# A change to a kernel

A Trainium2 kernel in raw Bass. Each change is traced through the code before it is run; then its result is given, and at the end why.

## The inputs

From the reference program:

~~~python
kernel_name = 'mk_lm_tower_d1_tok_ids512_r4_48e948'
~~~

The reference program's inputs, by name, type and shape:

~~~text
x: int32 [16, 512]
L0_tok_emb_table: float32 [16, 89]
L0_tok_proj_w: float32 [528, 39]
L0_tok_proj_b: float32 [39]
L0_attn_W_qkv: float32 [128, 384]
L0_attn_b_qkv: float32 [384]
L0_attn_W_out: float32 [128, 128]
L0_attn_b_out: float32 [128]
L0_ffn_router_w: float32 [128, 8]
L0_ffn_router_b: float32 [8]
L0_ffn_Wi: float32 [8, 128, 512]
L0_ffn_Wh: float32 [8, 128, 512]
L0_ffn_b: float32 [8, 512]
L0_ffn_Wo: float32 [8, 128, 128]
L0_ffn_bo: float32 [8, 128]
~~~

## The kernel

This version passes the check below. Parts that the changes do not touch are left out, as marked.

~~~python
import concourse.bass as bass
from concourse import mybir
from contextlib import ExitStack
def lm_tower_kernel(nc, x_ids, frame_ids, emb_table, proj_w, proj_b, w_qkv, b_qkv, w_out, b_out,
                    router_w, router_b, wi, wh, b_lstm, wo, bo,
                    dft, vocab_col, vocab_rows, frame_rows, ident_dram, head_ones, band, parity, expert_m8, out):
    f32, f16, bf16, i32 = mybir.dt.float32, mybir.dt.float16, mybir.dt.bfloat16, mybir.dt.int32
    u16 = mybir.dt.uint16
    ALU = mybir.AluOpType
    ACT = mybir.ActivationFunctionType
    X = mybir.AxisListType.X
    P = 128
    STEPS, SEQ = x_ids.shape
    VOCAB, D_EMB = 16, 89
    D = w_out.shape[0]
    D_ENC = D - D_EMB
    NFFT, NFREQ = dft.shape[0], dft.shape[2]
    NFR = SEQ // NFFT + 1
    HEADS, DH = 8, 16
    NW = 64
    TF = SEQ - NW
    CH = TF // NW
    PAD = 8
    QB = 16
    KB = QB + 2 * PAD
    NBLK = TF // QB
    HB = NBLK // 2
    E = wi.shape[0]
    K = 2
    TILES = SEQ // P
    EPS = 1e-5
    W_SCALE, V_SCALE = 2.0 ** 6, 2.0 ** 8
    UNSCALE = 1.0 / (W_SCALE * V_SCALE)
    I, F, G, O = 0, 1, 2, 3
    ORDER = (I, G, F, O)
    HI, LO = 0, 1
    NG = 4
    Q_SCALE = 2.0 ** 4
    SP_AT = dict(ids=-8, qbd=1, vz=5, rows=25, wrow=28)
    PE_AT = dict(emb=-5, xT=-2, qkv=-1, summary=2, window=4, feature=10, values=15, proj=16, projT=17, x2T=20,
                 logits=21, maskT=25)
    ACT_AT = dict(h=-5, xT=-2, qkv=-1, split=0, summary=4, window=7, pr_hi=11, feature=12, proj=16, x2T=20,
                  choice=22, maskT=25)
    DVE_AT = dict(onehot=-6, moments=-4, xn=-3, pw=0, q_lo=0, kv_lo=1, v_win=2, w_max=3, s_max=5, s_sub=6, w_sum=7,
                  w_out=8, s_sum=9, s_norm=10, f_max=11, p_lo=12, p_T=13, f_sum=14, f_part=14, attn=15,
                  moments2=18, xn2=19, x_lo=21, choice1=22, choice2=22, weights=23)
    EARLY = 8
    MASKS_AT = 26
    YT_AT, YBACK_AT, YADD_AT = 5, 6, 7
    WT0 = 64
    XM_AT = 30
    ENC0 = 32
    ctx = ExitStack()
    with ctx:
        def sb(name, shape, dt=f32):
            return ctx.enter_context(nc.sbuf_tensor(name, shape, dt))
        def pb(name, shape, dt=f32):
            return ctx.enter_context(nc.psum_tensor(name, shape, dt))
        def sem(name):
            return ctx.enter_context(nc.semaphore(name))
        wi_sb = sb("wi_sb", [P, E, 2, 4 * P], f16)
        wh_sb = sb("wh_sb", [P, E, 2, 4 * P], f16)
        wo_sb = sb("wo_sb", [P, E, P])
        bias_sb = sb("bias_sb", [P, E, 4])
        C = sb("C", [P, E, K * SEQ])
        Hs = sb("Hs", [P, E, 2, K * SEQ], f16)
        tmp = sb("tmp", [P, 7, K * SEQ])
# ... lines 68 to 75 left out
        table = sb("table", [ENC0 + NFR, D])
# ... lines 77 to 82 left out
        xn = sb("xn", [P, TILES, D])
# ... lines 84 to 86 left out
        kf = sb("kf", [P, TF + 2 * PAD])
# ... lines 88 to 90 left out
        ids = prod[0:VOCAB, :].bitcast(i32)
        ew = sb("ew", [P, NW * (CH + 1)])
        red = sb("red", [P, NW])
# ... lines 94 to 135 left out
        mhalf = sb("mhalf", [P, TILES])
        gates = pb("gates", [P, 2, K * SEQ])
        yp = pb("yp", [P, SEQ])
        FB = pb("FB", [P, SEQ])
        FA = pb("FA", [P, 2, SEQ])
        stage = C[:, :, :]
        wi_st, wh_st = stage[:, 0:4, :], stage[:, 4:8, :]
        def gate_at(gate, e):
            return {I: e % 2, G: 2 + e % 2, F: 4, O: 5 + e % 2}[gate]
        TANH_C = gate_at(F, 0)
        NBJ = STEPS * NFR
        fid = tmp[0:NFFT, 2, 512:512 + NBJ].bitcast(i32)
        diag_flat = diag[:, :, :, :].rearrange("p j g d -> p (j g d)")
        diag16 = diag_flat.bitcast(f16).rearrange("p (j m v) -> p j m v", j=NBLK, v=2)
        onehot64 = diag_flat.bitcast(f16)[0:NFFT, 2 * VOCAB * NBJ:3 * VOCAB * NBJ]
        mag = diag_flat[0:NFREQ, 0:VOCAB * NBJ]
        dft_sb = tmp[0:NFFT, 2, 0:2 * NFREQ]
        dft16 = tmp[0:NFFT, 2, 256:256 + 2 * NFREQ].bitcast(f16).rearrange("n (v f) -> n v f", v=2)
        vrow = tmp[0:NFFT, 2, 128:128 + VOCAB]
        pw_sb = tmp[0:NFREQ, 3, 0:VOCAB * D_ENC]
        pbias = tmp[0:D_ENC, 3, 900:901]
        encT = tmp[0:D_ENC, 3, 640:640 + NBJ]
        encA = tmp[:, 3, 800:800 + D_ENC]
        encB = tmp[0:NBJ - P, 3, 848:848 + D_ENC]
        SC = 384
        NSC = VOCAB * NBJ // SC
        sq = tmp[0:NFREQ, 0:2, 0:SC]
        enc_dram = nc.dram_tensor("enc_scratch", (NBJ, D_ENC), f32, kind="Internal").ap()
        mask_dram = nc.dram_tensor("mask_scratch", (STEPS, K * E, SEQ), f16, kind="Internal").ap()
        mw_dram = nc.dram_tensor("mw_scratch", (STEPS, E, SEQ), f32, kind="Internal").ap()
        s_wi_load = sem("s_wi_load")
        s_wh_load = sem("s_wh_load")
        s_wo_load = sem("s_wo_load")
        s_const = sem("s_const")
        s_stft_in = sem("s_stft_in")
        s_zero = sem("s_zero")
        s_whi = sem("s_whi")
        s_wlo = sem("s_wlo")
        s_prep = sem("s_prep")
        s_oh64 = sem("s_oh64")
        s_dft_hi = sem("s_dft_hi")
        s_dft_lo = sem("s_dft_lo")
        s_dft = sem("s_dft")
        s_sq = sem("s_sq")
        s_msq = sem("s_msq")
# ... lines 181 to 211 left out
        S = {n: sem("f_" + n) for n in names.split()}
        def is_zero(b):
            return isinstance(b, int) and b == 0
        def is_one(b):
            return isinstance(b, int) and b == 1
        def run_front(front, t, s):
            if s == 0 and t == 0:
                for u in range(-EARLY, 0):
                    front(u, 1)
            if s + 1 < STEPS:
                front(t, s + 1)
            if s + 2 < STEPS and t >= NG * E - EARLY:
                front(t - NG * E, s + 2)
        def run_steps(step):
            for s in range(STEPS):
                step(s, s % 2, s == 0, s == STEPS - 1)
        def gates_to(s, e, g):
            if s == 0:
                return e * (NG - 1) + (g + 1 if g < 2 else NG - 1)
            return E * (NG - 1) + ((s - 1) * E + e) * NG + g + 1
        def row(ap):
            return ap.rearrange("(a n) -> a n", a=1)
        def col(ap):
            return ap.rearrange("(n a) -> n a", a=1)
# ... lines 236 to 243 left out
        block = ctx.enter_context(nc.Block())
        @block.sync
        def _(sp):
            def load(dst, src, s):
                sp.dma_start(dst, src).then_inc(s, 16)
            load(fid, frame_ids, s_stft_in)
            load(dft_sb, dft.rearrange("n c f -> n (c f)"), s_stft_in)
            load(vrow, vocab_rows, s_stft_in)
            load(pw_sb.rearrange("f (v o) -> f v o", v=VOCAB), proj_w.rearrange("(f v) o -> f v o", v=VOCAB), s_stft_in)
            load(pbias, proj_b.rearrange("(n a) -> n a", a=1), s_stft_in)
            for dst, src in consts:
                load(dst, src, s_const)
            load(wi_st.rearrange("p a (b n) -> p (a b) n", b=2), wi.rearrange("e i n -> i e n"), s_wi_load)
            load(wh_st.rearrange("p a (b n) -> p (a b) n", b=2), wh.rearrange("e i n -> i e n"), s_wh_load)
            load(wo_sb[:, :, :], wo.rearrange("e i n -> i e n"), s_wo_load)
            sp.wait_ge(s_enc_sb, 2)
            load(enc_dram[0:P, :], encA, s_enc_out)
            load(enc_dram[P:NBJ, :], encB, s_enc_out)
            sp.wait_ge(s_enc_out, 32)
            def front(t, b):
                if t == SP_AT["ids"]:
                    sp_ids(b)
                if t == SP_AT["qbd"]:
                    sp.wait_ge(S["qlo"], b + 1)
                    if not is_zero(b):
                        sp.wait_ge(S["O"], b)
                    for g in range(NG):
                        load(diag[32 * g:32 * g + 32, :, g, :],
                             pr[32 * g:32 * g + 32, :].rearrange("p (j d) -> p j d", j=NBLK), S["qbd"])
                if t == SP_AT["vz"]:
                    sp.wait_ge(S["vwin"], b + 1)
                    sp.wait_ge(S["S"], b + 1)
                    for g in range(NG):
                        load(diag[32 * g:32 * g + 32, :, g, :], vwj[32 * g:32 * g + 32, :, :], S["vz"])
                if t == SP_AT["rows"]:
                    sp.wait_ge(S["mrow"], b + 1)
                    sp.wait_ge(s_enc_out, 32)
                    load(mask_dram[bass.ds(b, 1), :, :].rearrange("a r t -> (a r) t"), mrow[:, :], S["mout"])
                if t == SP_AT["wrow"]:
                    sp.wait_ge(S["wT"], b + 1)
                    load(mw_dram[b, :, :], wT, S["wout"])
            def sp_ids(b):
                if not is_zero(b):
                    sp.wait_ge(S["onehot"], b)
                    sp.wait_ge(S["emb"], b)
                    sp.wait_ge(S["ef"], b)
                sp.wait_ge(s_enc_out, 32)
                load(ids, x_ids[bass.ds(b, 1), :].to_broadcast([VOCAB, SEQ]), S["ids"])
                load(table[ENC0:ENC0 + NFR, D_EMB:D],
                     enc_dram.rearrange("(b j) o -> b j o", j=NFR)[bass.ds(b, 1), :, :].rearrange("a j o -> (a j) o"),
                     S["enc"])
            def mask_in(s, e):
                if e == 0:
                    sp.wait_ge(S["mout"], (s + 1) * 16)
                if e >= 2 or not is_zero(s):
                    sp.wait_ge(s_xm, s * E + e - 1)
                sp.wait_ge(s_enc_out, 32)
                src = mask_dram[bass.ds(s, 1), :, :].rearrange("a (k e) t -> (a k) e t", k=K)[:, e, :]
                sp.dma_start(masks[:, e % 2, :, :], src.rearrange("(a k) t -> a k t", a=1)
                             .to_broadcast([P, K, SEQ])).then_inc(s_mask_in[e % 2], 16)
            def rows_in(s, e):
                if e == 0:
                    sp.wait_ge(S["mout"], (s + 1) * 16)
                    sp.wait_ge(S["wout"], (s + 1) * 16)
                n = s * E + e
                if n >= 2:
                    sp.wait_ge(s_z, n - 1)
                sp.dma_start(rowk1[:, e % 2, :], mask_dram[s, E + e:E + e + 1, :].to_broadcast([P, SEQ])) \
                    .then_inc(s_row_in[e % 2], 16)
                sp.dma_start(roww[:, e % 2, :], mw_dram[s, e:e + 1, :].to_broadcast([P, SEQ])) \
                    .then_inc(s_row_in[e % 2], 16)
            def store(s, par):
                sp.wait_ge(s_yadd, s + 1)
                sp.wait_ge(s_enc_out, 32)
                sp.dma_start(out[bass.ds(s, 1), :, :].rearrange("a (t p) d -> p (a t) d", p=P),
                             h2[:, par, :, :]).then_inc(s_out, 16)
            def step(s, par, first, last):
                for t in range(NG * E):
                    e, g = t // NG, t % NG
                    if t == 9 and not first:
                        store(s - 1, 1 - par)
                    run_front(front, t, s)
                    if g == 1 and e < E - 2:
                        mask_in(s, e + 2)
                    if t in (MASKS_AT, MASKS_AT + 1) and not last:
                        mask_in(s + 1, t - MASKS_AT)
                    if g == 3 and e < E - 1:
                        rows_in(s, e + 1)
                    elif g == 3 and not last:
                        rows_in(s + 1, 0)
            for t in range(-EARLY, NG * E):
                front(t, 0)
            mask_in(0, 0)
            mask_in(0, 1)
            rows_in(0, 0)
            run_steps(step)
            store(STEPS - 1, (STEPS - 1) % 2)
            sp.wait_ge(s_out, 16 * STEPS)
        @block.tensor
        def _(pe):
            mm = nc.tensor.matmul
            pe.wait_ge(s_stft_in, 80)
            pe.wait_ge(s_dft_lo, 1)
            for c in range(NSC):
                if c >= 2:
                    pe.wait_ge(s_sq, 2 * (c - 1))
                if c % 2 == 0:
                    pe.wait_ge(s_oh64, c // 2 + 1)
                for r in range(2):
                    for v in (HI, LO):
                        last = mm(gates[0:NFREQ, c % 2, r * SEQ:r * SEQ + SC], dft16[:, v, r * NFREQ:(r + 1) * NFREQ],
                                  onehot64[:, c * SC:(c + 1) * SC], start=(v == HI), stop=(v == LO))
                    last.then_inc(s_dft, 1)
            pe.wait_ge(s_mag, 1)
            for v in range(VOCAB):
                last = mm(FA[0:D_ENC, 0, 0:NBJ], pw_sb[:, v * D_ENC:(v + 1) * D_ENC], mag[:, v * NBJ:(v + 1) * NBJ],
                          start=(v == 0), stop=(v == VOCAB - 1))
            last.then_inc(s_encT, 1)
            pe.wait_ge(s_const, 16 * len(consts))
            pe.wait_ge(s_encT_sb, 1)
            for (c0, n, at) in ((0, P, 0), (P, NBJ - P, 64)):
                last = nc.tensor.transpose(FA[0:n, 1, at:at + D_ENC], encT[:, c0:c0 + n], ident[0:D_ENC, 0:D_ENC])
            last.then_inc(s_enc, 1)
            def front(t, b):
                b1 = b + 1
                if t == PE_AT["emb"]:
                    pe.wait_ge(S["onehot"], b1)
                    pe.wait_ge(S["enc"], 16 * b1)
                    if not is_zero(b):
                        pe.wait_ge(S["mrow"], b)
                        pe.wait_ge(S["wT"], b)
                    for i in range(TILES):
                        last = mm(FB[:, i * D:(i + 1) * D], rows[0:ENC0 + NFR, i * P:(i + 1) * P], table[:, :],
                                  start=True, stop=True)
                    last.then_inc(S["emb"], 1)
                if t == PE_AT["xT"]:
                    pe.wait_ge(S["xn"], b1)
                    pe.wait_ge(S["hsb"], b1)
                    for i in range(TILES):
                        last = nc.tensor.transpose(FB[:, i * P:(i + 1) * P], xn[:, i, :], ident[:, :])
                    last.then_inc(S["xnTp"], 1)
                if t == PE_AT["qkv"]:
                    pe.wait_ge(S["xnT"], b1)
                    for j, dst, s in ((0, FA[:, 0, :], "qp"), (1, FA[:, 1, :], "kp"), (2, FB[:, :], "vp")):
                        mm(dst, wqkv_sb[:, j * D:(j + 1) * D], xnT[:, :], start=True, stop=True).then_inc(S[s], 1)
                if t == PE_AT["summary"]:
                    pe.wait_ge(S["pw"], b1)
                    pe.wait_ge(S["v"], b1)
                    mm(FB[:, :], hones[:, :], prod[:, :], start=True, stop=True).then_inc(S["sw"], 1)
                if t == PE_AT["window"]:
                    pe.wait_ge(S["qbd"], 64 * b1)
# ... lines 395 to 406 left out
                if t == PE_AT["feature"]:
                    pe.wait_ge(S["pf"], b1)
                    mm(FB[:, 0:TF], hones[:, :], prod[:, 0:TF], start=True, stop=True).then_inc(S["sf"], 1)
                if t == PE_AT["values"]:
                    pe.wait_ge(S["prT"], b1)
# ... lines 412 to 463 left out
            def unit_y(s, e):
                pe.wait_ge(s_z, s * E + e + 1)
                mm(yp[:, :], wo_sb[:, e, :], z32[:, :], start=False, stop=(e == E - 1)).then_inc(s_y, 1)
            def y_bias(s):
                pe.wait_ge(S["wT"], s + 1)
                if s:
                    pe.wait_ge(s_yadd, s)
                mm(yp[:, :], bo_sb[WT0:WT0 + E, :], wT, start=True, stop=False).then_inc(S["ybo"], 1)
            def y_back(s):
                pe.wait_ge(s_yT, s + 1)
                for i in range(TILES):
                    last = nc.tensor.transpose(yp[:, i * P:(i + 1) * P], yT_sb[:, i * P:(i + 1) * P], ident[:, :])
                last.then_inc(s_yback, 1)
            def step(s, par, first, last):
                for t in range(NG * E):
                    e, g = t // NG, t % NG
                    if not first or ORDER[g] != F:
                        unit_gate(s, e, g, first)
                    if g == 0 and e == 2:
                        y_bias(s)
                    if g == 0 and e >= 2:
                        unit_y(s, e - 2)
                    elif g == 0 and not first:
                        unit_y(s - 1, e - 2 + E)
                    if t == YBACK_AT and not first:
                        y_back(s - 1)
                    run_front(front, t, s)
            pe.wait_ge(s_const, 16 * len(consts))
            pe.wait_ge(s_zero, 1)
            pe.wait_ge(s_prep, 3)
            for t in range(-EARLY, NG * E):
                front(t, 0)
            pe.wait_ge(s_wlo, 7)
            pe.wait_ge(s_wohalf, 1)
            run_steps(step)
            unit_y(STEPS - 1, E - 2)
            unit_y(STEPS - 1, E - 1)
            y_back(STEPS - 1)
        @block.scalar
        def _(act):
            A = nc.scalar.activation
            act.wait_ge(s_stft_in, 80)
            A(dft16[:, HI, :], dft_sb, ACT.Copy, scale=V_SCALE).then_inc(s_dft_hi, 1)
            for c in range(NSC):
                act.wait_ge(s_dft, 2 * c + 2)
                if c >= 1:
                    act.wait_ge(s_msq, c)
                for r in range(2):
                    A(sq[:, r, :], gates[0:NFREQ, c % 2, r * SEQ:r * SEQ + SC], ACT.Square,
                      scale=1.0 / V_SCALE).then_inc(s_sq, 1)
            act.wait_ge(s_msq, NSC)
            A(mag, mag, ACT.Sqrt).then_inc(s_mag, 1)
            def front(t, b):
                b1 = b + 1
                if t == ACT_AT["h"]:
                    act.wait_ge(S["emb"], b1)
                    if not is_zero(b):
                        act.wait_ge(S["h2"], b)
                    A(h_sb[:, :, :].rearrange("p t d -> p (t d)"), FB[:, :], ACT.Copy).then_inc(S["hsb"], 1)
                if t == ACT_AT["xT"]:
                    act.wait_ge(S["xnTp"], b1)
                    A(xnT[:, :], FB[:, :], ACT.Copy).then_inc(S["xnT"], 1)
                if t == ACT_AT["qkv"]:
                    act.wait_ge(s_prep, 3)
                    act.wait_ge(S["qp"], b1)
                    if not is_zero(b):
                        act.wait_ge(S["S"], b)
                    A(qT[:, :], FA[:, 0, :], ACT.Identity, bias=bqkv_sb[:, 0:1], scale=DH ** -0.5).then_inc(S["q"], 1)
                    act.wait_ge(S["q"], b1)
                    if not is_zero(b):
# ... lines 534 to 539 left out
                    A(kw[:, :], FA[:, 1, 0:NW], ACT.Identity, bias=bqkv_sb[:, 1:2])
                    A(kf[:, PAD:PAD + TF], FA[:, 1, NW:SEQ], ACT.Identity, bias=bqkv_sb[:, 1:2]).then_inc(S["k"], 1)
                    act.wait_ge(S["vp"], b1)
                    A(vw[:, :], FB[:, 0:NW], ACT.Identity, bias=bqkv_sb[:, 2:3])
                    A(vf[:, PAD:PAD + TF], FB[:, NW:SEQ], ACT.Identity, bias=bqkv_sb[:, 2:3]).then_inc(S["v"], 1)
                if t == ACT_AT["split"]:
                    if not is_zero(b):
                        act.wait_ge(S["mout"], 16 * b)
                    act.wait_ge(S["k"], b1)
                    A(khl[:, HI, :], kf[:, :], ACT.Copy, scale=Q_SCALE).then_inc(S["khi"], 1)
                    act.wait_ge(S["v"], b1)
                    A(vp16[:, :, HI], vf[:, :], ACT.Copy, scale=Q_SCALE).then_inc(S["vhi"], 1)
                if t == ACT_AT["summary"]:
                    act.wait_ge(S["dw"], b1)
                    A(ew[:, :], prod[:, :], ACT.Exp).then_inc(S["ew"], 1)
                if t == ACT_AT["window"]:
                    act.wait_ge(S["dS"], b1)
                    A(pr[:, :], pr[:, :], ACT.Exp, scale=1.0 / (Q_SCALE * Q_SCALE)).then_inc(S["eS"], 1)
                if t == ACT_AT["pr_hi"]:
                    act.wait_ge(S["pn"], b1)
                    A(pr16[:, :, HI], vwin[:, :], ACT.Copy, scale=V_SCALE).then_inc(S["phi"], 1)
                if t == ACT_AT["feature"]:
                    act.wait_ge(S["df"], b1)
                    A(ew[:, 0:TF], prod[:, 0:TF], ACT.Exp).then_inc(S["ef"], 1)
                if t == ACT_AT["proj"]:
                    act.wait_ge(S["projT"], b1)
# ... lines 566 to 573 left out
                if t == ACT_AT["maskT"]:
                    act.wait_ge(S["mwp"], b1)
                    if not is_zero(b):
                        act.wait_ge(S["mout"], 16 * b)
                    A(mrow[:, :], FB[0:K * E, :], ACT.Copy).then_inc(S["mrow"], 1)
                    if not is_zero(b):
                        act.wait_ge(S["wout"], 16 * b)
                        act.wait_ge(S["ybo"], b)
                    A(wT, FB[WT0:WT0 + E, :], ACT.Copy).then_inc(S["wT"], 1)
            def gate_tanh(s, e, g, first):
                gate = ORDER[g]
# ... lines 585 to 593 left out
                A(tmp[:, gate_at(gate, e), :], gates[:, (n - 1) % 2, :], ACT.Tanh, bias=bias_sb[:, e, gate:gate + 1],
                  scale=UNSCALE).then_inc(s_tanh, 1)
            def cell_tanh(s, e):
                act.wait_ge(s_c, s * E + e + 1)
                if s == 0 and e:
                    act.wait_ge(s_h, e)
                A(tmp[:, TANH_C, :], C[:, e, :], ACT.Tanh, scale=0.5).then_inc(s_tc, 1)
            def split_hi(s, e):
                act.wait_ge(s_h, s * E + e + 1)
                A(Hs[:, e, HI, :], tmp[:, gate_at(O, e), :], ACT.Copy, scale=V_SCALE).then_inc(s_hhi, 1)
            def y_out(s):
                act.wait_ge(s_y, (s + 1) * E)
                A(yT_sb, yp[:, :], ACT.Copy).then_inc(s_yT, 1)
            def step(s, par, first, last):
                for t in range(NG * E):
                    e, g = t // NG, t % NG
                    if not first or ORDER[g] != F:
                        gate_tanh(s, e, g, first)
                    if t == YT_AT and not first:
                        y_out(s - 1)
                    if g == 0 and e and not last:
                        split_hi(s, e - 1)
                    elif g == 0 and not e and not first:
                        split_hi(s - 1, E - 1)
                    if g == 3:
                        cell_tanh(s, e)
                    run_front(front, t, s)
            par_of = lambda b: PAR[0]
            PAR = [0]
            def split_w_hi(src, dst, f, s_load):
                    act.wait_ge(s_load, 16)
                    v = src.rearrange("p a (b n) -> p (a b) n", b=2)
                    for c0, c1, half in ((0, 2, 0.5), (2, 3, 1.0), (3, 4, 0.5)):
                        A(dst[:, :, HI, c0 * P:c1 * P], v[:, :, c0 * P:c1 * P], ACT.Copy,
                          scale=W_SCALE * f * half).then_inc(s_whi, 1)
            split_w_hi(wi_st, wi_sb, 1.0, s_wi_load)
            act.wait_ge(s_encT, 1)
            A(encT, FA[0:D_ENC, 0, 0:NBJ], ACT.Identity, bias=pbias).then_inc(s_encT_sb, 1)
            act.wait_ge(s_enc, 1)
            A(encA, FA[:, 1, 0:D_ENC], ACT.Copy).then_inc(s_enc_sb, 1)
            A(encB, FA[0:NBJ - P, 1, 64:64 + D_ENC], ACT.Copy).then_inc(s_enc_sb, 1)
            act.wait_ge(s_const, 16 * len(consts))
            split_w_hi(wh_st, wh_sb, 0.5, s_wh_load)
            for t in range(-EARLY, NG * E):
                front(t, 0)
            def step_p(s, par, first, last):
                PAR[0] = 1 - par
                step(s, par, first, last)
            run_steps(step_p)
            y_out(STEPS - 1)
        @block.vector
        def _(dve):
            V = nc.vector
            TT, TS, STT = V.tensor_tensor, V.tensor_scalar, V.scalar_tensor_tensor
            dve.wait_ge(s_stft_in, 80)
            NV = VOCAB // 3 + 1
            for v0 in range(0, VOCAB, NV):
                v1 = min(VOCAB, v0 + NV)
                TT(onehot64[:, v0 * NBJ:v1 * NBJ].rearrange("p (v n) -> p v n", n=NBJ),
                   fid.rearrange("p (a n) -> p a n", a=1).to_broadcast([NFFT, v1 - v0, NBJ]),
                   vrow[:, v0:v1].rearrange("p (v a) -> p v a", a=1).to_broadcast([NFFT, v1 - v0, NBJ]),
                   ALU.is_equal).then_inc(s_oh64, 1)
                if v0 == 0:
                    dve.wait_ge(s_dft_hi, 1)
                    STT(out=dft16[:, LO, :], in0=dft_sb, scalar=V_SCALE, in1=dft16[:, HI, :],
                        op0=ALU.mult, op1=ALU.subtract).then_inc(s_dft_lo, 1)
            dve.wait_ge(s_const, 16 * len(consts))
            V.tensor_copy(identb[:, :], ident[:, :]).then_inc(s_prep, 1)
            V.tensor_copy(bandb[:, :], band_sb[:, :]).then_inc(s_prep, 1)
            TS(bqkv_sb[:, 0:1], bqkv_sb[:, 0:1], DH ** -0.5, None, ALU.mult)
            TS(parq[:, :], par_sb[:, :], Q_SCALE * 2.0 ** 12, None, ALU.mult)
            TS(bias_sb[:, :, I:F + 1], bias_sb[:, :, I:F + 1], 0.5, None, ALU.mult)
            TS(bias_sb[:, :, O:O + 1], bias_sb[:, :, O:O + 1], 0.5, None, ALU.mult).then_inc(s_prep, 1)
            for c in range(NSC):
                dve.wait_ge(s_sq, 2 * c + 2)
                TT(mag[:, c * SC:(c + 1) * SC], sq[:, 0, :], sq[:, 1, :], ALU.add).then_inc(s_msq, 1)
            def split_w_lo(a, b):
                parts = [(src.rearrange("p a (b n) -> p (a b) n", b=2)[:, :, c0 * P:c1 * P],
                          dst[:, :, :, c0 * P:c1 * P], W_SCALE * f * half)
                         for src, dst, f in ((wi_st, wi_sb, 1.0), (wh_st, wh_sb, 0.5))
                         for c0, c1, half in ((0, 2, 0.5), (2, 3, 1.0), (3, 4, 0.5))]
                for n, (src, dst, scale) in list(enumerate(parts))[a:b]:
                    dve.wait_ge(s_whi, n + 1)
                    STT(out=dst[:, :, LO, :], in0=src, scalar=scale, in1=dst[:, :, HI, :],
                        op0=ALU.mult, op1=ALU.subtract).then_inc(s_wlo, 1)
            def wait(name, n):
                dve.wait_ge(S[name], n)
            def norm_stats(src, names):
                for i in range(TILES):
                    last = V.bn_stats(stats[:, i, :], src(i))
                last.then_inc(S[names[0]], 1)
                return last
            def c3(ap, n):
                return ap.rearrange("p (n c) -> p n c", n=n)
            def bc(ap, n, c):
                return ap.rearrange("p (n a) -> p n a", a=1).to_broadcast([P, n, c])
            def front(t, b, q):
                b1 = b + 1
                if t == DVE_AT["onehot"]:
                    wait("ids", 16 * b1)
                    if not is_zero(b):
                        wait("emb", b)
                    TS(rows[0:VOCAB, :], ids, vcol[:, 0:1], None, ALU.is_equal).then_inc(S["onehot"], 1)
                if t == DVE_AT["moments"]:
                    wait("hsb", b1)
# ... lines 699 to 704 left out
                    wait("bnag", b1)
                    TS(veps[:, :], mv[:, :, 1], EPS, None, ALU.add).then_inc(S["veps"], 1)
                for at, ready, src, dst in (("xn", "rstd", lambda i: h_sb[:, i, :], "xn"),
                                            ("xn2", "rstd2", lambda i: h2[:, q, i, :], "xn2")):
# ... lines 709 to 713 left out
                if t == DVE_AT["pw"]:
# ... lines 715 to 717 left out
                    TT(p3[:, :, 0], qT[:, 0:NW], kw[:, :], ALU.mult)
                    TT(p3[:, :, 1:CH + 1], bc(qT[:, 0:NW], NW, CH), c3(kf[:, PAD:PAD + TF], NW), ALU.mult).then_inc(S["pw"], 1)
                if t == DVE_AT["q_lo"]:
                    wait("qhi", b1)
# ... lines 722 to 839 left out
                M = lambda i: m4[:, i, :]
# ... lines 841 to 885 left out
            def masked_input(s, e, par, xfirst):
                dve.wait_ge(s_mask_in[e % 2], s * (16 * E // 2) + 16 * (e // 2 + 1))
                if e == 0:
                    dve.wait_ge(S["xlo"], s + 1)
                if not xfirst:
                    n = s * E + e - 2
                    dve.wait_ge(s_gate, gates_to(n // E, n % E, NG - 1))
                xv = xs[:, par, :, :].rearrange("p (a v) t -> p a v t", a=1).to_broadcast([P, K, 2, SEQ])
                mv_ = masks[:, e % 2, :, :].rearrange("p k (a t) -> p k a t", a=1).to_broadcast([P, K, 2, SEQ])
                TT(xm[:, e % 2, :, :, :], xv, mv_, ALU.mult).then_inc(s_xm, 1)
            def hidden(s, e):
                dve.wait_ge(s_tc, s * E + e + 1)
                dve.wait_ge(s_tanh, gates_to(s, e, 3))
                at = tmp[:, gate_at(O, e), :]
                STT(out=at, in0=at, scalar=1.0, in1=tmp[:, TANH_C, :],
                    op0=ALU.add, op1=ALU.mult).then_inc(s_h, 1)
            def hidden_lo(s, e):
                dve.wait_ge(s_hhi, s * E + e + 1)
                STT(out=Hs[:, e, LO, :], in0=tmp[:, gate_at(O, e), :], scalar=V_SCALE, in1=Hs[:, e, HI, :],
                    op0=ALU.mult, op1=ALU.subtract).then_inc(s_hlo, 1)
            def input_part(s, e, first):
                dve.wait_ge(s_tanh, gates_to(s, e, 1))
                at_i, at_g = tmp[:, gate_at(I, e), :], tmp[:, gate_at(G, e), :]
                if first:
                    STT(out=C[:, e, :], in0=at_i, scalar=1.0, in1=at_g,
                        op0=ALU.add, op1=ALU.mult).then_inc(s_c, 1)
                    return
                STT(out=at_i, in0=at_i, scalar=1.0, in1=at_g,
                    op0=ALU.add, op1=ALU.mult).then_inc(s_u, 1)
            def cell(s, e):
                dve.wait_ge(s_tanh, gates_to(s, e, 2))
                at_f = tmp[:, gate_at(F, e), :]
                STT(out=at_f, in0=at_f, scalar=1.0, in1=C[:, e, :],
                    op0=ALU.add, op1=ALU.mult).then_inc(s_v, 1)
                dve.wait_ge(s_v, s * E + e - E + 1)
                dve.wait_ge(s_u, s * E + e - E + 1)
                STT(out=C[:, e, :], in0=at_f, scalar=0.5, in1=tmp[:, gate_at(I, e), :],
                    op0=ALU.mult, op1=ALU.add).then_inc(s_c, 1)
            def chosen(s, e):
                n = s * E + e
                dve.wait_ge(s_row_in[e % 2], 32 * (s * (E // 2) + e // 2 + 1))
                if s < STEPS - 1:
                    dve.wait_ge(s_hlo, n + 1)
                else:
                    dve.wait_ge(s_h, n + 1)
                at = tmp[:, gate_at(O, e), :]
                V.copy_predicated(at[:, 0:SEQ], rowk1[:, e % 2, :].bitcast(u16), at[:, SEQ:2 * SEQ]).then_inc(s_sel, 1)
                if n:
                    dve.wait_ge(s_y, n)
                dve.wait_ge(s_sel, n + 1)
                TT(z32[:, :], at[:, 0:SEQ], roww[:, e % 2, :], ALU.mult).then_inc(s_z, 1)
            def add_y(s, par):
                dve.wait_ge(s_yback, s + 1)
                dve.wait_ge(S["h2"], s + 1)
                flat = h2[:, par, :, :].rearrange("p t d -> p (t d)")
                TT(flat, flat, yp[:, :], ALU.add).then_inc(s_yadd, 1)
            def step(s, par, first, last):
                for t in range(NG * E):
                    e, g = t // NG, t % NG
                    if g == 0 and e:
                        hidden(s, e - 1)
                    elif g == 0 and not first:
                        hidden(s - 1, E - 1)
                    if g == 1 and e < E - 1:
                        masked_input(s, e + 1, par, first and e == 0)
                    if g == 1 and e and not last:
                        hidden_lo(s, e - 1)
                    elif g == 1 and not e and not first:
                        hidden_lo(s - 1, E - 1)
                    if t == XM_AT and not last:
                        masked_input(s + 1, 0, 1 - par, False)
                    if g == 2 and e:
                        chosen(s, e - 1)
                    elif g == 2 and not first:
                        chosen(s - 1, E - 1)
                    if t == YADD_AT and not first:
                        add_y(s - 1, 1 - par)
                    run_front(lambda u, b: front(u, b, b % 2), t, s)
                    if g == 1:
                        input_part(s, e, first)
                    if g == 2 and not first:
                        cell(s, e)
            dve.wait_ge(s_zero, 1)
            for t in range(-EARLY, NG * E):
                front(t, 0, 0)
                if t == DVE_AT["moments"]:
                    split_w_lo(0, 4)
                if t == DVE_AT["w_max"]:
                    split_w_lo(4, 6)
                if t == DVE_AT["moments2"]:
                    dve.wait_ge(s_wo_load, 16)
                    TS(wo_sb[:, :, :], wo_sb[:, :, :], 0.5, None, ALU.mult).then_inc(s_wohalf, 1)
                    dve.wait_ge(s_wlo, 6)
                    V.memset(Hs[:, 0, 0, 0:2], 0.0).then_inc(s_wlo, 1)
            masked_input(0, 0, 0, True)
            run_steps(step)
            hidden(STEPS - 1, E - 1)
            chosen(STEPS - 1, E - 1)
            add_y(STEPS - 1, (STEPS - 1) % 2)
        @block.gpsimd
        def _(pool):
            G_ = nc.gpsimd
            G_.memset(kf[:, 0:PAD], 0.0)
            G_.memset(kf[:, PAD + TF:], 0.0)
            G_.memset(vf[:, 0:PAD], 0.0)
            G_.memset(vf[:, PAD + TF:], 0.0)
            G_.memset(mhalf[:, :], -0.5)
            pool.wait_ge(s_dft, 2 * NSC)
            pool.wait_ge(s_enc, 1)
            G_.memset(diag_flat, 0.0).then_inc(s_zero, 1)
            def front(t, b):
                b1 = b + 1
                for at, ve, rs in (("moments", "veps", "rstd"), ("moments2", "veps2", "rstd2")):
                    if t == DVE_AT[at]:
                        pool.wait_ge(S[ve], b1)
                        G_.tensor_tensor(rstd[:, :], veps[:, :], mhalf[:, :], ALU.pow).then_inc(S[rs], 1)
            def step(s, par, first, last):
                for t in range(NG * E):
                    run_front(front, t, s)
            pool.wait_ge(s_zero, 1)
            for t in range(-EARLY, NG * E):
                front(t, 0)
            run_steps(step)
def kernel(**inputs):
    import numpy as np
    import concourse.bacc as bacc
    from concourse import mybir as mb
    from concourse.bass_utils import run_bass_kernel_spmd as run
    ids = np.ascontiguousarray(inputs["x"])
    STEPS, SEQ = ids.shape
    NFFT, VOCAB, ENC0, D_EMB, D = 64, 16, 32, 89, 128
    NFR, NFREQ, P, DH, PAD, QB, E = SEQ // NFFT + 1, NFFT // 2 + 1, 128, 16, 8, 16, 8
    pos = np.arange(NFR)[None, :] * NFFT + np.arange(NFFT)[:, None] - NFFT // 2
    pos = np.abs(pos)
    pos = np.where(pos > SEQ - 1, 2 * (SEQ - 1) - pos, pos)
    frames = np.ascontiguousarray(ids[:, pos].transpose(1, 0, 2).reshape(NFFT, STEPS * NFR))
    n = np.arange(NFFT)
    window = 0.5 - 0.5 * np.cos(2.0 * np.pi * n / NFFT)
    ang = 2.0 * np.pi * np.outer(n, np.arange(NFREQ)) / NFFT
    dft = np.stack([window[:, None] * np.cos(ang), window[:, None] * np.sin(ang)], axis=1).astype(np.float32)
    frame_rows = np.zeros((ENC0 + NFR, SEQ), np.float32)
    frame_rows[ENC0 + np.arange(SEQ) * NFR // SEQ, np.arange(SEQ)] = 1.0
    table = np.zeros((ENC0 + NFR, D), np.float32)
    table[:VOCAB, :D_EMB] = inputs["L0_tok_emb_table"]
    head = np.arange(P) // DH
    q, key = np.arange(P) % QB, np.arange(QB + 2 * PAD)
    inside = (key[None, :] >= q[:, None]) & (key[None, :] <= q[:, None] + 2 * PAD)
    data = {
        "x_ids": ids, "frame_ids": frames, "emb_table_padded": table,
        "proj_w": inputs["L0_tok_proj_w"], "proj_b": inputs["L0_tok_proj_b"],
        "w_qkv": inputs["L0_attn_W_qkv"], "b_qkv": np.asarray(inputs["L0_attn_b_qkv"]).reshape(3, P).T,
        "w_out": inputs["L0_attn_W_out"], "b_out": inputs["L0_attn_b_out"],
        "router_w": inputs["L0_ffn_router_w"], "router_b": inputs["L0_ffn_router_b"],
        "wi": inputs["L0_ffn_Wi"], "wh": inputs["L0_ffn_Wh"], "b_lstm": np.asarray(inputs["L0_ffn_b"]).reshape(E, 4, P).transpose(2, 0, 1),
        "wo": inputs["L0_ffn_Wo"], "bo": inputs["L0_ffn_bo"],
        "dft": dft,
        "vocab_col": np.arange(VOCAB, dtype=np.float32)[:, None],
        "vocab_rows": np.tile(np.arange(VOCAB, dtype=np.float32), (NFFT, 1)),
        "frame_rows": frame_rows,
        "ident": np.eye(P, dtype=np.float32),
        "head_ones": (head[:, None] == head[None, :]).astype(np.float32),
        "band": np.where(inside, 0.0, -1.0e30).astype(np.float32),
        "parity": (np.stack([head % 2 == 0, head % 2 == 1], axis=1) * 2.0 ** -12).astype(np.float32),
        "expert_m8": np.tile(np.arange(E, dtype=np.float32) - E, (P, 1)),
    }
    nc = bacc.Bacc("TRN2", target_bir_lowering=False, num_devices=1)
    arrays, args = {}, []
    for name, a in data.items():
        a = np.ascontiguousarray(a)
        arrays["in_" + name] = a
        args.append(nc.dram_tensor("in_" + name, a.shape, mb.dt.from_np(a.dtype), kind="ExternalInput").ap())
    args.append(nc.dram_tensor("out_dram", (STEPS, SEQ, D), mb.dt.float32, kind="ExternalOutput").ap())
    lm_tower_kernel(nc, *args)
    r = run(nc, [arrays], core_ids=[0])
    return r.results[0]["out_dram"]
~~~

## The check

Each version is built for the chip and then run in the instruction-level simulator with its race detector on. The run must end, and the outputs must be finite and agree with the reference within bounds. A version can fail by a data race, a semaphore race, a deadlock, NaN or inf, wrong values, a read of memory that it has not written, or a refusal by the build. The simulator fills memory that was never written with NaN and refuses most reads of bytes that still belong to an earlier tile. The race detector takes semaphore waits and drains, with what follows from them, as order. Queue order serves between TensorE's matmuls and transposes, except in the row-tile case below; on another engine it does not order a compute instruction's write after an earlier compute instruction's read, whatever the distance. It also counts as data races, when nothing orders them, two engines on one PSUM bank and 32-partition quadrant, reads included; two matmuls from different row tiles of one tiling mode into one bank and quadrant; and two Pool instructions in which different Q7 cores both read or both write the same 16 partitions, the cores being counted from each operand's start partition. A wait on an engine's compute instruction covers its earlier compute instructions. Most reads of SBUF or PSUM bytes last written under another tensor's name are refused, padding included.

## Change 1, to the kernel above

~~~diff
--- before.py
+++ after.py
@@ -148,18 +148,21 @@
         diag_flat = diag[:, :, :, :].rearrange("p j g d -> p (j g d)")
         diag16 = diag_flat.bitcast(f16).rearrange("p (j m v) -> p j m v", j=NBLK, v=2)
         onehot64 = diag_flat.bitcast(f16)[0:NFFT, 2 * VOCAB * NBJ:3 * VOCAB * NBJ]
-        mag = diag_flat[0:NFREQ, 0:VOCAB * NBJ]
+        VH, GP = VOCAB // 2, 64
+        NP2 = GP + NFREQ
+        mag = diag_flat[0:NP2, 0:VH * NBJ]
         dft_sb = tmp[0:NFFT, 2, 0:2 * NFREQ]
-        dft16 = tmp[0:NFFT, 2, 256:256 + 2 * NFREQ].bitcast(f16).rearrange("n (v f) -> n v f", v=2)
+        dftz_flat = tmp[0:NFFT, 2, 660:660 + 2 * (NP2 + GP)]
+        dftz = dftz_flat.bitcast(f16).rearrange("n (v r f) -> n v r f", v=2, r=2)
         vrow = tmp[0:NFFT, 2, 128:128 + VOCAB]
-        pw_sb = tmp[0:NFREQ, 3, 0:VOCAB * D_ENC]
+        pw_sb = tmp[0:NP2, 3, 0:VH * D_ENC]
         pbias = tmp[0:D_ENC, 3, 900:901]
         encT = tmp[0:D_ENC, 3, 640:640 + NBJ]
         encA = tmp[:, 3, 800:800 + D_ENC]
         encB = tmp[0:NBJ - P, 3, 848:848 + D_ENC]
         SC = 384
-        NSC = VOCAB * NBJ // SC
-        sq = tmp[0:NFREQ, 0:2, 0:SC]
+        NSC = VH * NBJ // SC
+        sq = [tmp[0:NP2, 0:2, b * SEQ:b * SEQ + SC] for b in range(2)]
         enc_dram = nc.dram_tensor("enc_scratch", (NBJ, D_ENC), f32, kind="Internal").ap()
         mask_dram = nc.dram_tensor("mask_scratch", (STEPS, K * E, SEQ), f16, kind="Internal").ap()
         mw_dram = nc.dram_tensor("mw_scratch", (STEPS, E, SEQ), f32, kind="Internal").ap()
@@ -168,6 +171,10 @@
         s_wo_load = sem("s_wo_load")
         s_const = sem("s_const")
         s_stft_in = sem("s_stft_in")
+        s_dft_in = sem("s_dft_in")
+        s_pw_in = sem("s_pw_in")
+        s_pad = sem("s_pad")
+        s_dz = sem("s_dz")
         s_zero = sem("s_zero")
         s_whi = sem("s_whi")
         s_wlo = sem("s_wlo")
@@ -215,9 +222,6 @@
         def is_one(b):
             return isinstance(b, int) and b == 1
         def run_front(front, t, s):
-            if s == 0 and t == 0:
-                for u in range(-EARLY, 0):
-                    front(u, 1)
             if s + 1 < STEPS:
                 front(t, s + 1)
             if s + 2 < STEPS and t >= NG * E - EARLY:
@@ -247,26 +251,32 @@
             def load(dst, src, s):
                 sp.dma_start(dst, src).then_inc(s, 16)
             load(fid, frame_ids, s_stft_in)
-            load(dft_sb, dft.rearrange("n c f -> n (c f)"), s_stft_in)
             load(vrow, vocab_rows, s_stft_in)
-            load(pw_sb.rearrange("f (v o) -> f v o", v=VOCAB), proj_w.rearrange("(f v) o -> f v o", v=VOCAB), s_stft_in)
-            load(pbias, proj_b.rearrange("(n a) -> n a", a=1), s_stft_in)
+            sp.wait_ge(s_dz, 2)
+            for g in range(2):
+                load(pw_sb[g * GP:g * GP + NFREQ, :].rearrange("f (v o) -> f v o", v=VH),
+                     proj_w.rearrange("(f v) o -> f v o", v=VOCAB)[:, g * VH:(g + 1) * VH, :], s_pw_in)
+            load(pbias, proj_b.rearrange("(n a) -> n a", a=1), s_pw_in)
             for dst, src in consts:
                 load(dst, src, s_const)
             load(wi_st.rearrange("p a (b n) -> p (a b) n", b=2), wi.rearrange("e i n -> i e n"), s_wi_load)
             load(wh_st.rearrange("p a (b n) -> p (a b) n", b=2), wh.rearrange("e i n -> i e n"), s_wh_load)
             load(wo_sb[:, :, :], wo.rearrange("e i n -> i e n"), s_wo_load)
+            load(ids, x_ids[0:1, :].to_broadcast([VOCAB, SEQ]), S["ids"])
             sp.wait_ge(s_enc_sb, 2)
+            load(table[ENC0:ENC0 + NFR, D_EMB:D], encA[0:NFR, :], S["enc"])
             load(enc_dram[0:P, :], encA, s_enc_out)
             load(enc_dram[P:NBJ, :], encB, s_enc_out)
             sp.wait_ge(s_enc_out, 32)
             def front(t, b):
-                if t == SP_AT["ids"]:
+                if t == SP_AT["ids"] and not is_zero(b):
                     sp_ids(b)
                 if t == SP_AT["qbd"]:
                     sp.wait_ge(S["qlo"], b + 1)
                     if not is_zero(b):
                         sp.wait_ge(S["O"], b)
+                    else:
+                        sp.wait_ge(s_zero, 1)
                     for g in range(NG):
                         load(diag[32 * g:32 * g + 32, :, g, :],
                              pr[32 * g:32 * g + 32, :].rearrange("p (j d) -> p j d", j=NBLK), S["qbd"])
@@ -283,10 +293,9 @@
                     sp.wait_ge(S["wT"], b + 1)
                     load(mw_dram[b, :, :], wT, S["wout"])
             def sp_ids(b):
-                if not is_zero(b):
-                    sp.wait_ge(S["onehot"], b)
-                    sp.wait_ge(S["emb"], b)
-                    sp.wait_ge(S["ef"], b)
+                sp.wait_ge(S["onehot"], b)
+                sp.wait_ge(S["emb"], b)
+                sp.wait_ge(S["ef"], b)
                 sp.wait_ge(s_enc_out, 32)
                 load(ids, x_ids[bass.ds(b, 1), :].to_broadcast([VOCAB, SEQ]), S["ids"])
                 load(table[ENC0:ENC0 + NFR, D_EMB:D],
@@ -332,9 +341,9 @@
                     elif g == 3 and not last:
                         rows_in(s + 1, 0)
             for t in range(-EARLY, NG * E):
-                front(t, 0)
-            mask_in(0, 0)
-            mask_in(0, 1)
+                run_front(front, t, -1)
+                if t in (MASKS_AT, MASKS_AT + 1):
+                    mask_in(0, t - MASKS_AT)
             rows_in(0, 0)
             run_steps(step)
             store(STEPS - 1, (STEPS - 1) % 2)
@@ -342,22 +351,24 @@
         @block.tensor
         def _(pe):
             mm = nc.tensor.matmul
-            pe.wait_ge(s_stft_in, 80)
             pe.wait_ge(s_dft_lo, 1)
             for c in range(NSC):
                 if c >= 2:
                     pe.wait_ge(s_sq, 2 * (c - 1))
-                if c % 2 == 0:
-                    pe.wait_ge(s_oh64, c // 2 + 1)
+                pe.wait_ge(s_oh64, 2 * (c + 1))
                 for r in range(2):
-                    for v in (HI, LO):
-                        last = mm(gates[0:NFREQ, c % 2, r * SEQ:r * SEQ + SC], dft16[:, v, r * NFREQ:(r + 1) * NFREQ],
-                                  onehot64[:, c * SC:(c + 1) * SC], start=(v == HI), stop=(v == LO))
+                    for g in range(2):
+                        at = GP if g == 0 else 0
+                        for v in (HI, LO):
+                            last = mm(gates[0:NP2, c % 2, r * SEQ:r * SEQ + SC], dftz[:, v, r, at:at + NP2],
+                                      onehot64[:, g * VH * NBJ + c * SC:g * VH * NBJ + (c + 1) * SC],
+                                      start=(g == 0 and v == HI), stop=(g == 1 and v == LO))
                     last.then_inc(s_dft, 1)
             pe.wait_ge(s_mag, 1)
-            for v in range(VOCAB):
+            pe.wait_ge(s_pw_in, 48)
+            for v in range(VH):
                 last = mm(FA[0:D_ENC, 0, 0:NBJ], pw_sb[:, v * D_ENC:(v + 1) * D_ENC], mag[:, v * NBJ:(v + 1) * NBJ],
-                          start=(v == 0), stop=(v == VOCAB - 1))
+                          start=(v == 0), stop=(v == VH - 1))
             last.then_inc(s_encT, 1)
             pe.wait_ge(s_const, 16 * len(consts))
             pe.wait_ge(s_encT_sb, 1)
@@ -475,6 +486,8 @@
                     last = nc.tensor.transpose(yp[:, i * P:(i + 1) * P], yT_sb[:, i * P:(i + 1) * P], ident[:, :])
                 last.then_inc(s_yback, 1)
             def step(s, par, first, last):
+                if s == 1:
+                    pe.wait_ge(s_wlo, 7)
                 for t in range(NG * E):
                     e, g = t // NG, t % NG
                     if not first or ORDER[g] != F:
@@ -489,11 +502,11 @@
                         y_back(s - 1)
                     run_front(front, t, s)
             pe.wait_ge(s_const, 16 * len(consts))
-            pe.wait_ge(s_zero, 1)
+            pe.wait_ge(s_pad, 1)
             pe.wait_ge(s_prep, 3)
             for t in range(-EARLY, NG * E):
-                front(t, 0)
-            pe.wait_ge(s_wlo, 7)
+                run_front(front, t, -1)
+            pe.wait_ge(s_wlo, 3)
             pe.wait_ge(s_wohalf, 1)
             run_steps(step)
             unit_y(STEPS - 1, E - 2)
@@ -502,14 +515,18 @@
         @block.scalar
         def _(act):
             A = nc.scalar.activation
-            act.wait_ge(s_stft_in, 80)
-            A(dft16[:, HI, :], dft_sb, ACT.Copy, scale=V_SCALE).then_inc(s_dft_hi, 1)
+            act.dma_start(dft_sb, dft.rearrange("n c f -> n (c f)")).then_inc(s_dft_in, 16)
+            act.wait_ge(s_pad, 1)
+            A(red[:, 0:1], kf[:, 0:1], ACT.Sqrt)
+            act.wait_ge(s_dft_in, 16)
+            act.wait_ge(s_dz, 1)
+            A(dftz[:, HI, :, GP:NP2], dft_sb.rearrange("n (r f) -> n r f", r=2), ACT.Copy, scale=V_SCALE).then_inc(s_dft_hi, 1)
             for c in range(NSC):
                 act.wait_ge(s_dft, 2 * c + 2)
-                if c >= 1:
-                    act.wait_ge(s_msq, c)
+                if c >= 2:
+                    act.wait_ge(s_msq, c - 1)
                 for r in range(2):
-                    A(sq[:, r, :], gates[0:NFREQ, c % 2, r * SEQ:r * SEQ + SC], ACT.Square,
+                    A(sq[c % 2][:, r, :], gates[0:NP2, c % 2, r * SEQ:r * SEQ + SC], ACT.Square,
                       scale=1.0 / V_SCALE).then_inc(s_sq, 1)
             act.wait_ge(s_msq, NSC)
             A(mag, mag, ACT.Sqrt).then_inc(s_mag, 1)
@@ -626,16 +643,19 @@
                     for c0, c1, half in ((0, 2, 0.5), (2, 3, 1.0), (3, 4, 0.5)):
                         A(dst[:, :, HI, c0 * P:c1 * P], v[:, :, c0 * P:c1 * P], ACT.Copy,
                           scale=W_SCALE * f * half).then_inc(s_whi, 1)
-            split_w_hi(wi_st, wi_sb, 1.0, s_wi_load)
+            act.wait_ge(s_pw_in, 48)
             act.wait_ge(s_encT, 1)
             A(encT, FA[0:D_ENC, 0, 0:NBJ], ACT.Identity, bias=pbias).then_inc(s_encT_sb, 1)
             act.wait_ge(s_enc, 1)
             A(encA, FA[:, 1, 0:D_ENC], ACT.Copy).then_inc(s_enc_sb, 1)
             A(encB, FA[0:NBJ - P, 1, 64:64 + D_ENC], ACT.Copy).then_inc(s_enc_sb, 1)
             act.wait_ge(s_const, 16 * len(consts))
-            split_w_hi(wh_st, wh_sb, 0.5, s_wh_load)
             for t in range(-EARLY, NG * E):
-                front(t, 0)
+                run_front(front, t, -1)
+                if t == ACT_AT["h"]:
+                    split_w_hi(wi_st, wi_sb, 1.0, s_wi_load)
+                if t == ACT_AT["summary"]:
+                    split_w_hi(wh_st, wh_sb, 0.5, s_wh_load)
             def step_p(s, par, first, last):
                 PAR[0] = 1 - par
                 step(s, par, first, last)
@@ -645,18 +665,23 @@
         def _(dve):
             V = nc.vector
             TT, TS, STT = V.tensor_tensor, V.tensor_scalar, V.scalar_tensor_tensor
-            dve.wait_ge(s_stft_in, 80)
-            NV = VOCAB // 3 + 1
-            for v0 in range(0, VOCAB, NV):
-                v1 = min(VOCAB, v0 + NV)
-                TT(onehot64[:, v0 * NBJ:v1 * NBJ].rearrange("p (v n) -> p v n", n=NBJ),
-                   fid.rearrange("p (a n) -> p a n", a=1).to_broadcast([NFFT, v1 - v0, NBJ]),
-                   vrow[:, v0:v1].rearrange("p (v a) -> p v a", a=1).to_broadcast([NFFT, v1 - v0, NBJ]),
-                   ALU.is_equal).then_inc(s_oh64, 1)
+            V.memset(dftz_flat, 0.0).then_inc(s_dz, 1)
+            V.memset(pw_sb[32:GP, :], 0.0).then_inc(s_dz, 1)
+            dve.wait_ge(s_stft_in, 32)
+            for v0, v1 in ((0, 3), (3, 6), (6, 8)):
+                for g in range(2):
+                    a, n = g * VH + v0, v1 - v0
+                    TT(onehot64[:, a * NBJ:(a + n) * NBJ].rearrange("p (v n) -> p v n", n=NBJ),
+                       fid.rearrange("p (a n) -> p a n", a=1).to_broadcast([NFFT, n, NBJ]),
+                       vrow[:, a:a + n].rearrange("p (v a) -> p v a", a=1).to_broadcast([NFFT, n, NBJ]),
+                       ALU.is_equal).then_inc(s_oh64, 1)
                 if v0 == 0:
                     dve.wait_ge(s_dft_hi, 1)
-                    STT(out=dft16[:, LO, :], in0=dft_sb, scalar=V_SCALE, in1=dft16[:, HI, :],
-                        op0=ALU.mult, op1=ALU.subtract).then_inc(s_dft_lo, 1)
+                    STT(out=dftz[:, LO, :, GP:NP2], in0=dft_sb.rearrange("n (r f) -> n r f", r=2), scalar=V_SCALE,
+                        in1=dftz[:, HI, :, GP:NP2], op0=ALU.mult, op1=ALU.subtract).then_inc(s_dft_lo, 1)
+            for c in range(NSC):
+                dve.wait_ge(s_sq, 2 * c + 2)
+                TT(mag[:, c * SC:(c + 1) * SC], sq[c % 2][:, 0, :], sq[c % 2][:, 1, :], ALU.add).then_inc(s_msq, 1)
             dve.wait_ge(s_const, 16 * len(consts))
             V.tensor_copy(identb[:, :], ident[:, :]).then_inc(s_prep, 1)
             V.tensor_copy(bandb[:, :], band_sb[:, :]).then_inc(s_prep, 1)
@@ -664,9 +689,6 @@
             TS(parq[:, :], par_sb[:, :], Q_SCALE * 2.0 ** 12, None, ALU.mult)
             TS(bias_sb[:, :, I:F + 1], bias_sb[:, :, I:F + 1], 0.5, None, ALU.mult)
             TS(bias_sb[:, :, O:O + 1], bias_sb[:, :, O:O + 1], 0.5, None, ALU.mult).then_inc(s_prep, 1)
-            for c in range(NSC):
-                dve.wait_ge(s_sq, 2 * c + 2)
-                TT(mag[:, c * SC:(c + 1) * SC], sq[:, 0, :], sq[:, 1, :], ALU.add).then_inc(s_msq, 1)
             def split_w_lo(a, b):
                 parts = [(src.rearrange("p a (b n) -> p (a b) n", b=2)[:, :, c0 * P:c1 * P],
                           dst[:, :, :, c0 * P:c1 * P], W_SCALE * f * half)
@@ -965,16 +987,16 @@
                         input_part(s, e, first)
                     if g == 2 and not first:
                         cell(s, e)
-            dve.wait_ge(s_zero, 1)
+            dve.wait_ge(s_pad, 1)
             for t in range(-EARLY, NG * E):
-                front(t, 0, 0)
-                if t == DVE_AT["moments"]:
-                    split_w_lo(0, 4)
-                if t == DVE_AT["w_max"]:
-                    split_w_lo(4, 6)
+                run_front(lambda u, b: front(u, b, b % 2), t, -1)
+                if t == DVE_AT["xn"]:
+                    split_w_lo(0, 3)
                 if t == DVE_AT["moments2"]:
                     dve.wait_ge(s_wo_load, 16)
                     TS(wo_sb[:, :, :], wo_sb[:, :, :], 0.5, None, ALU.mult).then_inc(s_wohalf, 1)
+                if t == DVE_AT["weights"]:
+                    split_w_lo(3, 6)
                     dve.wait_ge(s_wlo, 6)
                     V.memset(Hs[:, 0, 0, 0:2], 0.0).then_inc(s_wlo, 1)
             masked_input(0, 0, 0, True)
@@ -989,7 +1011,7 @@
             G_.memset(kf[:, PAD + TF:], 0.0)
             G_.memset(vf[:, 0:PAD], 0.0)
             G_.memset(vf[:, PAD + TF:], 0.0)
-            G_.memset(mhalf[:, :], -0.5)
+            G_.memset(mhalf[:, :], -0.5).then_inc(s_pad, 1)
             pool.wait_ge(s_dft, 2 * NSC)
             pool.wait_ge(s_enc, 1)
             G_.memset(diag_flat, 0.0).then_inc(s_zero, 1)
@@ -1004,7 +1026,7 @@
                     run_front(front, t, s)
             pool.wait_ge(s_zero, 1)
             for t in range(-EARLY, NG * E):
-                front(t, 0)
+                run_front(front, t, -1)
             run_steps(step)
 def kernel(**inputs):
     import numpy as np
~~~

### Trace

1. The diff, hunk by hunk.
- Layout: `mag` becomes 97 partitions x `VH*NBJ`; `dftz` replaces `dft16` at `tmp[0:64,2,660:982]`; `pw_sb` is 97 x 312; `NSC` halves; `sq` becomes two views.
- New semaphores `s_dft_in`, `s_pw_in`, `s_pad`, `s_dz`.
- `run_front` loses the early block for b=1; prologues call `run_front(front, t, -1)`.
- SP: `pw_sb` loads wait `s_dz`; ids and table rows for b=0 load early; `qbd` for b=0 waits `s_zero`; `mask_in(0,·)` moves to t=26, 27.
- PE: four-matmul DFT groups; waits on `s_pw_in`, `s_pad` (was `s_zero`), `s_wlo` 3 and 7.
- ACT: own DMA of `dft_sb`, a Sqrt into `red[:,0:1]`, double-buffered `sq`, `split_w_hi` moved into the prologue.
- DVE: two memsets, new one-hot chunks, `mag` loop earlier, `split_w_lo` regrouped, `s_pad` for `s_zero`.
- Pool: `s_pad` on the `mhalf` memset.

2. Shapes. `encB` has `NBJ - P` rows and `SC = 384` divides 16·NBJ; NFR = 9, STEPS = 16 gives NBJ = 144, old NSC = 6, new NSC = 1152/384 = 3. `dftz_flat` is 322 fp32 = 644 f16 = 2·2·161. `fid` ends at 656, `dftz` at 982 < 1024. `sq[1]` spans columns 512:896 of rows 0, 1. `pw_sb` ends at 312, below `encT` at 640. No overlap.

3. DFT values. Data sit at columns 64:97 of 161, zeros elsewhere from `V.memset(dftz_flat, 0.0)`. For g=0, `at=64` puts data in outputs 0:33; for g=1, `at=0` puts data in outputs 64:97. Outputs 33:64 are zero. One `start` per (c, r) group, each in its own 512-column bank of `gates`. One-hot chunks end at columns 432, 864, 1152 per half; c=0, 1, 2 need 384, 768, 1152 and wait `s_oh64` 2, 4, 6. The HI copy waits `s_dz` 1 and `s_dft_in` 16; the LO op waits `s_dft_hi`, which follows both. Correct and ordered.

4. `pw_sb`. The memset covers partitions 32:64, the g=0 load writes 0:33; `sp.wait_ge(s_dz, 2)` puts the load after the memset on row 32. Three loads give `s_pw_in` 48, waited by PE and ACT. `s_stft_in` is two loads, 32. Rows 33:64 are zero times zero `mag`.

5. `sq`. ACT c=2 rewrites `sq[0]` after `s_msq` 1; DVE c waits `s_sq` 2c+2; PE c=2 waits `s_sq` 2 before reusing `gates[:,0]`. `mag` (fp32 0:1152) and `onehot64` (fp32 2304:3456) stay apart.

6. The Sqrt. Is `kf[:,0:1]` written? `s_pad` is on the last of five Pool memsets and a wait covers the earlier ones. The write to `red` precedes the instruction raising `s_dft_hi`, which DVE waits on, so later DVE writers of `red` follow it. The five memsets are unchanged and write different bytes.

7. The diag memset without `s_zero` on PE and DVE. Pool zeroes `diag_flat` after `s_dft` 6 and `s_enc` 1, after all `mag` readers. The `qbd` loads for b=0 now wait `s_zero`; PE `window` waits `S["qbd"]`, and `vz` follows on SP. Pool's `rstd` also follows `pool.wait_ge(s_zero, 1)`, so DVE from `xn` on is covered. Before that, DVE `onehot` and `moments` and PE `emb` touch no diag view in the printed lines.

8. Early loads. `ids` writes `prod[0:16]` unwaited at the start; `prod` is its own declaration among the left-out lines, and DVE `onehot` waits `ids` 16. The table load writes `table[32:41, 89:128]` from `encA[0:9]` after `s_enc_sb` 2. Does it race the const load of the padded table? ACT raised `s_enc_sb` after `s_enc`, which PE raised after `pe.wait_ge(s_const, ...)`. Ordered. Counts stay 16·b1. `encA` is overwritten later by gate tanh, which follows PE `emb` and its wait on `S["enc"]`.

9. Schedule with s=-1. `front(t,0)` runs for t=-8..31 and `front(t-32,1)` for t≥24, the pattern of the later steps, the last two aside. On SP, `sp_ids(1)` at t=24 waits `onehot`, `emb`, `ef` 1, raised by t≤12. PE `emb(1)` at t=27 waits `mrow`, `wT` 1 from ACT t=25. ACT `h(1)` at t=27 waits `h2` 1. `mask_in(0,0)` at t=26 waits `mout` 16 from t=25. ACT `qkv(1)` at t=31 precedes step 0, as at any step edge. No cycle appears.

10. Weight split. ACT `wi` HI follows `h` at t=-5 and raises `s_whi` 1..3; DVE `split_w_lo(0,3)` at t=-3 waits for those. ACT `wh` HI follows t=4, raising 4..6; DVE at t=23 uses them. `t == ACT_AT["h"]` matches once, as the loop's t is -5 once. The loads wait on nothing beyond `s_dz`. No deadlock.

11. Staging overwrite. `wi_st`, `wh_st` alias `C`. DVE `input_part(0,e,first)` writes `C[:,e,:]`. Are DVE's reads of the stage ordered before? `dve.wait_ge(s_wlo, 6)` at t=23 covers all six LO ops, and through `s_whi` 6 the ACT reads. It precedes step 0 on DVE. Closed by that line.

12. PE weights. Step 0 waits `s_wlo` 3, which covers `wi` HI and LO. `wh` LO and the `Hs[:,0,0,0:2]` memset are covered by `s_wlo` 7 at s==1. `unit_gate` is left out; its `first` argument and the separate s==1 wait are all that the printed lines show. Independently, step 0 gates consume `xm`, written by `masked_input(0,0,...)` after the memset on DVE. ACT `split_hi(0,0)` writes `Hs[:,0,HI]` after `s_h` 1, a later DVE instruction, which covers the memset.

13. Semaphore thresholds. `s_wlo` and `s_dz` are raised by DVE only, in program order; `s_whi` by ACT only. `S["ids"]` for b=1 is issued after `onehot` 1, which follows the wait for 16; `S["enc"]` likewise after `emb` 1. Each DMA wait is a full total.

14. PSUM. PE `emb(0)` writes FB while ACT may still copy `encB` from FA: different banks, and `S["enc"]` follows `s_enc_sb` 2 anyway. PE `qkv` writes FA after `xnT`, an ACT instruction later than those copies. `gates` reuse at step 0 follows `s_mag`. All DFT matmuls have K=64 from partition 0 and the projection K=97 from partition 0, one row position.

15. Legality. Memset starts at partition 32 with 32 partitions; DMAs from ACT and SBUF to SBUF on SP are plain same-dtype copies. STT inputs both start at partition 0; matmul outputs are 384 columns.

16. Weighing. No step found a fault. The riskiest new access is step 0's write of `C` over the `wh` staging, closed by `dve.wait_ge(s_wlo, 6)`, followed by the diag zeroing against `qbd`, closed by `sp.wait_ge(s_zero, 1)`. Residual risk lies in the left-out parts of `front` and `unit_gate`. The forecast is a pass.

Verdict before the run: it passes the check (chance of passing: 72 in 100).

### Result

The version passed the check. It also gave the right result on a Trainium2 chip.

## Why change 1 passed

A near version failed with a data race:

~~~text
RaceCondition: Serialization hazard (Pool instruction with Q7 core 2 writing SBUF partitions 32-47 then Pool instruction with Q7 core 0 writing SBUF partitions 32-47): the earlier instruction is Pool instruction #9 and engine Pool is only synchronized with Pool instructions through #4 when the current instruction issues; two Q7 cores both reading, or both writing, the same 16 SBUF partitions at the same time can corrupt data and hang the Pool engine (seen on trn2 hardware). Make the Pool engine wait for the earlier instruction's completion before it issues the current one.
Earlier instruction:
I-19836 :  PL Memset out=[dt.float32@tmp_set+2708:[[7168, 64], [1, 322]]] mode=Const constant=0 
[cut]
~~~

From that version to this one:

~~~diff
--- before.py
+++ after.py
@@ -175,4 +175,5 @@
         s_pw_in = sem("s_pw_in")
         s_pad = sem("s_pad")
+        s_dz = sem("s_dz")
         s_zero = sem("s_zero")
         s_whi = sem("s_whi")
@@ -252,5 +253,5 @@
             load(fid, frame_ids, s_stft_in)
             load(vrow, vocab_rows, s_stft_in)
-            sp.wait_ge(s_pad, 1)
+            sp.wait_ge(s_dz, 2)
             for g in range(2):
                 load(pw_sb[g * GP:g * GP + NFREQ, :].rearrange("f (v o) -> f v o", v=VH),
@@ -519,4 +520,5 @@
             A(red[:, 0:1], kf[:, 0:1], ACT.Sqrt)
             act.wait_ge(s_dft_in, 16)
+            act.wait_ge(s_dz, 1)
             A(dftz[:, HI, :, GP:NP2], dft_sb.rearrange("n (r f) -> n r f", r=2), ACT.Copy, scale=V_SCALE).then_inc(s_dft_hi, 1)
             for c in range(NSC):
@@ -664,4 +666,6 @@
             V = nc.vector
             TT, TS, STT = V.tensor_tensor, V.tensor_scalar, V.scalar_tensor_tensor
+            V.memset(dftz_flat, 0.0).then_inc(s_dz, 1)
+            V.memset(pw_sb[32:GP, :], 0.0).then_inc(s_dz, 1)
             dve.wait_ge(s_stft_in, 32)
             for v0, v1 in ((0, 3), (3, 6), (6, 8)):
@@ -1008,6 +1012,4 @@
             G_.memset(vf[:, 0:PAD], 0.0)
             G_.memset(vf[:, PAD + TF:], 0.0)
-            G_.memset(dftz_flat, 0.0)
-            G_.memset(pw_sb[32:GP, :], 0.0)
             G_.memset(mhalf[:, :], -0.5).then_inc(s_pad, 1)
             pool.wait_ge(s_dft, 2 * NSC)
~~~

The fragile place is the zero padding that this change adds: `dftz_flat` (partitions 0-63) and `pw_sb[32:GP, :]` (partitions 32-63). The near version zeroed both on Pool, back to back, with no wait between them. The message's earlier memset is `dftz_flat`: offset 2708 = 2·1024 + 660, 64 partitions, 322 elements. It starts at partition 0, so core 2 writes partitions 32-47. The later instruction is cut from the message; the only Pool instruction of that version that fits is `G_.memset(pw_sb[32:GP, :], 0.0)`, which starts at 32 and gives those partitions to core 0.

The deciding rule comes from the message: two Q7 cores must not both write the same 16 partitions unordered, even at different bytes. The Trainium skill, GPSIMD Engine Reference, adds that program order on Pool does not order the cores.

This version issues both memsets on VectorE, each with `.then_inc(s_dz, 1)`. `act.wait_ge(s_dz, 1)` orders the HI copy into `dftz` after the first. `sp.wait_ge(s_dz, 2)` orders the g=0 `pw_sb` load, which rewrites partition 32, after the second. The Pool memsets that remain (`kf`, `vf`, `mhalf`, `diag_flat`) all start at partition 0, so each partition keeps one core.

The trace in hindsight. The forecast was right. Steps 3 and 4 decided it through the two `s_dz` waits, but no step saw why those memsets must not stand on Pool unordered. Step 6 closed on "write different bytes", which does not protect against this hazard; the shared start partition 0 does. Its "unchanged" is false: the `mhalf` memset gains `.then_inc(s_pad, 1)`. Step 8's "unwaited at the start" is false: the `ids` load is issued after `sp.wait_ge(s_dz, 2)`. Step 2 inferred STEPS = 16. Step 3's "its own 512-column bank" overstates: c=0 and c=2 use the same banks of `gates[:, 0]`, ordered by the `s_sq` wait that step 5 names. Step 15's 384 columns hold for the DFT matmuls only; the projection writes NBJ = 144. Steps 7, 8, 9 and 12 rested on left-out lines (`front`, `prod`, `unit_gate`); the pass settles those doubts for this version.

To carry over. When a change adds a memset that starts at a partition other than 0, check its engine. On Pool, count the Q7 cores from each operand's start partition and compare with the neighbouring Pool instructions, since different bytes in the same 16 partitions still conflict, when unordered, if different Q7 cores both read or both write those partitions.
